# Two gated cross-attention layers with dense and mixture-of-experts feed-forward blocks

A Trainium2 kernel in raw Bass, and a series of changes to it. Each change is traced through the code, then its result is given.

The kernel updates 16 batch rows of 100 latents through two attention layers, L0 and L1, each followed by a gated feed-forward block, the second one a mixture of eight experts. Every attention loop runs `LOOPS` = 8 iterations over two contexts, which SP loads into the two halves of `raw` under `ctx_in0` and `ctx_in1`. In attention PE computes transposes, projection pieces and, from fp16 high and low parts, scores and value products; ACT does the exponentials and the high parts, DVE the maxima, the statistics and part of the low parts, and Pool the normalisation and the other low parts. All projection pieces and later the expert weight transposes share one PSUM bank, `side`, handed on by `piece_ready`, `piece_hi` and `piece_done` or by `w_turned`, `w_hi` and `w_lo`. All order between engines comes from counted semaphores, whose targets in the attention loops are computed from layer, iteration and step.

## The inputs

The reference program's inputs, by name, type and shape:

~~~text
x: float32 [16, 100, 128]
ctx_1024: float32 [16, 1444, 128]
g_xattn: float32 [2]
g_ffn: float32 [2]
L0_xattn_ln_m_w: float32 [128]
L0_xattn_ln_m_b: float32 [128]
L0_xattn_ln_l_w: float32 [128]
L0_xattn_ln_l_b: float32 [128]
L0_xattn_Wq: float32 [128, 512]
L0_xattn_Wkv: float32 [128, 1024]
L0_xattn_Wout: float32 [512, 128]
L0_ffn_weight: float32 [128, 128]
L0_ffn_aux_weight1: float32 [128, 128]
L0_ffn_aux_weight2: float32 [128, 128]
L0_ffn_bias: float32 [128]
L1_xattn_Wq: float32 [1024, 128]
L1_xattn_Wk: float32 [1024, 128]
L1_xattn_Wv: float32 [1024, 128]
L1_xattn_Wo: float32 [128, 1024]
L1_xattn_bo: float32 [128]
L1_ffn_W_in: float32 [128, 128]
L1_ffn_in_norm_w: float32 [128]
L1_ffn_Wr: float32 [8, 128]
L1_ffn_expert_bias: float32 [8]
L1_ffn_Wg: float32 [8, 512, 128]
L1_ffn_Wu: float32 [8, 512, 128]
L1_ffn_Wd: float32 [8, 128, 512]
L1_ffn_enorm_w: float32 [8, 128]
L1_ffn_out_norm_w: float32 [128]
L1_ffn_W_out: float32 [128, 128]
~~~

## The kernel

This version passes the check below. Parts that the changes do not touch are left out, as marked.

~~~python
from contextlib import ExitStack
import concourse.bass as bass
from concourse import mybir
F32 = mybir.dt.float32
F16 = mybir.dt.float16
ALU = mybir.AluOpType
ACT = mybir.ActivationFunctionType
AX = mybir.AxisListType
P = 128
B, NQ, C = 16, 100, 128
NK = 1444
KT = (NK + P - 1) // P
KLAST = NK - (KT - 1) * P
CH = NK // 4
DH = 64
LN_EPS = 1e-5
RMS_EPS = 1.1920928955078125e-07
E, FF = 8, 512
FT = FF // P
WSCALE = 256.0
GROUP = 4
class Layer:
# ... lines 23 to 53 left out
LOOPS = B // 2
class Count:
    def __init__(self, per0, per1, extra=0, credit=0):
        self.per = (per0, per1)
        self.base = (credit, credit + per0 * (LOOPS * L0.N + extra))
    def at(self, layer, i, n, k=0):
        per = self.per[layer.index]
        return i * (per * layer.N) + (self.base[layer.index] + per * n + k)
def flamingo_kernel(nc, a):
    ctx = ExitStack()
    with ctx:
        def sb(name, shape, dt=F32):
            return ctx.enter_context(nc.sbuf_tensor(name, shape, dt))
        def sem(name):
            return ctx.enter_context(nc.semaphore(name))
# ... lines 69 to 75 left out
        KW = (KT + 1) * P
        XThi = sb("XThi", [P, 2, KW], F16)
        XTlo = sb("XTlo", [P, 2, KW], F16)
        QW = L1.T * P
# ... lines 80 to 85 left out
        ZT = sb("ZT", [P, 2, QW])
# ... lines 87 to 126 left out
        LATC = slice(KT * P, KT * P + NQ)
        wraw = sb("wraw", [P, 48, C])
        wT = sb("wT", [P, 20, C])
        score = ctx.enter_context(nc.psum_tensor("score", [P, 4, 512], F32))
        turn = ctx.enter_context(nc.psum_tensor("turn", [P, 2, 512], F32))
        vbank = ctx.enter_context(nc.psum_tensor("vbank", [P, 512], F32))
        side = ctx.enter_context(nc.psum_tensor("side", [P, 512], F32))
        S = {n: sem(n) for n in """waited down_copied null_ready score_copied var_ready rstd_ready ms_ready coef_ready acc_ready act_ready ahi_ready alo_ready coef_step ctx_in0 ctx_in1 down_ready dve_chain
# ... lines 135 to 151 left out
        class PieceCount:
            def __init__(self, kinds):
                def n(seq):
                    return sum(s[0] in kinds for s in seq)
                self.kinds = kinds
                self.loop = (n(L0.flat), n(L1.flat))
                self.pro = (n(L0.prologue), n(L1.prologue))
                self.start = (0, self.pro[0] + LOOPS * self.loop[0] + n(L0.tail))
            def prologue(self, layer, m):
                return self.start[layer.index] + sum(s[0] in self.kinds for s in layer.prologue[:m])
            def at(self, layer, i, m):
                done = sum(s[0] in self.kinds for s in (layer.flat + layer.tail)[:m])
                return i * self.loop[layer.index] + (self.start[layer.index] + self.pro[layer.index] + done)
        every = PieceCount("ZOQX")
        split = PieceCount("QX")
        def operands_complete(layer, par):
            last = [m for m, s in enumerate(layer.flat) if s[0] in "QX" and s[1] == par]
            return max(last) + 1
        PREPARED = B + 1
        def prepared(layer, i, ahead, per=1):
            return i * (2 * per) + (PREPARED * layer.index + ahead + 1) * per
        def loaded(layer, i, ahead):
            return i * 32 + ((LOOPS + 1) * layer.index + ahead // 2 + 1) * 32
        GLUE = B // GROUP
        CHUNKS, UNITS = 8, 8 * FT
        NORM_PARAMS, PARAMS = 6, 6
        FIRST_WEIGHTS, WEIGHTS = 3, 10
        def half(block, h):
            return block[(h % 2) * DH:(h % 2 + 1) * DH, :]
        def fold_groups():
            def turns(src, dst):
                return (0, wT[:, dst:dst + 4, :], 1.0, [(wraw[:, src + s, :], None) for s in range(4)])
# ... lines 184 to 197 left out
        FOLD = fold_groups()
        FOLDS = len(FOLD)
        FIRST_FOLDS = 3 + 2 * L0.heads // GROUP
        def qcols(k):
            return slice(k * GROUP * NQ, (k + 1) * GROUP * NQ)
        block = ctx.enter_context(nc.Block())
        @block.sync
        def _(sp):
            def row(v):
                return v.rearrange("(a c) -> a c", a=1)
            def small_param(dst, src, done):
                sp.dma_start(dst, row(a[src]).to_broadcast([P, dst.shape[1]])).then_inc(S[done], 16)
            def load(src, par):
                full = src[0:(KT - 1) * P, :].rearrange("(t p) c -> p t c", p=P)
                sp.dma_start(raw[:, par, 0:KT - 1, :], full).then_inc(S[f"ctx_in{par}"], 16)
                sp.dma_start(raw[:KLAST, par, KT - 1, :], src[(KT - 1) * P:NK, :]).then_inc(S[f"ctx_in{par}"], 16)
# ... lines 214 to 216 left out
            for at, n, src in ((0, 4, a["L0_xattn_Wq"].rearrange("c (k e) -> c k e", e=P)),
                               (4, 8, a["L0_xattn_Wkv"].rearrange("c (k e) -> c k e", e=P)),
                               (12, 4, a["L0_xattn_Wout"].rearrange("(k e) c -> e k c", e=P))):
                sp.dma_start(wraw[:, at:at + n, :], src).then_inc(S["first_weights_in"], 16)
            small_param(gin[:, 0:2], "g_xattn", "norm_params_in")
            small_param(gin[:, 2:4], "g_ffn", "norm_params_in")
# ... lines 223 to 225 left out
            for at, n, src in ((16, 8, a["L1_xattn_Wq"].rearrange("(k e) c -> e k c", e=P)),
                               (24, 8, a["L1_xattn_Wk"].rearrange("(k e) c -> e k c", e=P)),
                               (32, 8, a["L1_xattn_Wv"].rearrange("(k e) c -> e k c", e=P)),
                               (40, 8, a["L1_xattn_Wo"].rearrange("c (k e) -> c k e", e=P))):
                sp.dma_start(wraw[:, at:at + n, :], src).then_inc(S["weights_in"], 16)
            for s, w in enumerate(("L0_ffn_weight", "L0_ffn_aux_weight1", "L0_ffn_aux_weight2",
                                   "L1_ffn_W_in", "L1_ffn_W_out")):
# ... lines 233 to 240 left out
            for L in (L0, L1):
                if L is L1:
                    sp.wait_ge(S["values_done"], prepared(L0, LOOPS - 1, 2))
                    sp.wait_ge(S["piece_done"], every.at(L0, LOOPS - 1, len(L0.flat + L0.tail)))
                    load(c[0], 0)
                load(c[1], 1)
                with sp.Fori(0, LOOPS - 1) as i:
                    for par in range(2):
                        sp.wait_ge(S["values_done"], prepared(L, i, par))
                        sp.sem_inc(S["waited"], 1)
                        m = operands_complete(L, 1) if par else 0
                        sp.wait_ge(S["piece_done"], every.at(L, i, m))
                        sp.sem_inc(S["waited"], 1)
                        load(c[bass.ds(2 * i + 2 + par, 1), :, :].rearrange("a k c -> (a k) c"), par)
                sp.wait_ge(S["values_done"], prepared(L, LOOPS - 1, 0))
                sp.wait_ge(S["piece_done"], every.at(L, LOOPS - 1, 0))
                load(c[0], 0)
                if L.lat:
                    sp.wait_ge(S["values_done"], prepared(L, LOOPS - 1, 1))
                    sp.wait_ge(S["piece_done"], every.at(L, LOOPS - 1, operands_complete(L, 1)))
                    load(c[1], 1)
            def load_expert(ep, e):
                for at, src in ((0, a["L1_ffn_Wg"][bass.ds(e, 1)].rearrange("a (k p) d -> p (a k) d", p=P)),
                                (4, a["L1_ffn_Wu"][bass.ds(e, 1)].rearrange("a (k p) d -> p (a k) d", p=P)),
                                (8, a["L1_ffn_Wd"][bass.ds(e, 1)].rearrange("a o (k p) -> o (a k) p", p=P))):
                    at += ep * 3 * FT
                    sp.dma_start(wraw[:, at:at + FT, :], src).then_inc(S[f"moe_in{ep}"], 16)
            sp.wait_ge(S["fold_done"], FOLDS)
            load_expert(0, 0)
            load_expert(1, 1)
            with sp.Fori(0, E // 2 - 1) as i:
                for ep in range(2):
                    sp.wait_ge(S["w_lo"], i * 6 + 3 * (ep + 1))
                    sp.sem_inc(S["waited"], 1)
                    load_expert(ep, 2 * i + 2 + ep)
            sp.wait_ge(S["w_lo"], 3 * (E - 1))
            load_expert(0, 0)
            sp.wait_ge(S["moe_in0"], 48 * (E // 2 + 1))
# ... lines 279 to 282 left out
        def _(pool):
            pool.sem_inc(S["alo_ready"], 1)
            nc.gpsimd.memset(raw[:, :, KT - 1, :], 0.0).then_inc(S["pad_ready"], 1)
            nc.gpsimd.memset(ident[:, :], 0.0).then_inc(S["ident_ready"], 1)
            pool.wait_ge(S["ident_ready"], 1)
            nc.gpsimd.affine_select(out=ident[:, :], in_=ident[:, :], compare_op=ALU.not_equal, fill=1.0, base=0,
# ... lines 289 to 302 left out
            def prepare(L, i, ahead, bq):
                par = ahead % 2
                X = raw[:, par, :, :]
                done = prepared(L, i, ahead)
                if L.lat:
                    pool.wait_ge(S["stats_ready"], done)
                    nc.gpsimd.tensor_tensor(rstd_k[:, :], var_k[:, :], minus_half[:, 0:KT], ALU.pow).then_inc(S["scaled"], 1)
                    pool.wait_ge(S["scaled"], prepared(L, i, ahead, 3) - 2)
                    pool.sem_inc(S["waited"], 1)
                    for t in range(KT):
# ... lines 313 to 331 left out
            def power(n):
                pool.wait_ge(S["var_ready"], n)
                nc.gpsimd.tensor_tensor(small[:NQ, 2, :], small[:NQ, 1, :], minus_half[:NQ, :],
                                        ALU.pow).then_inc(S["rstd_ready"], 1)
# ... lines 336 to 364 left out
        def _(pe):
# ... lines 366 to 390 left out
            def glue_transposes(n):
                for k in range(GLUE):
                    pe.wait_ge(S["xq_ready"], n * GLUE + k + 1)
                    for s in range(GROUP):
                        b = k * GROUP + s
                        last = tr(score[:, k, s * NQ:(s + 1) * NQ], xq[:NQ, b, :], ident[:NQ, :NQ])
                    last.then_inc(S["glue_T_ready"], 1)
# ... lines 398 to 401 left out
            def attention(L):
# ... lines 403 to 446 left out
                def turn_group(i, n, k):
                    pe.wait_ge(S["exp_done"], exp_c.at(L, i, n))
                    pe.wait_ge(S["pt_lo"], ptlo_c.at(L, i, n, k - 1))
                    for s in range(min(GROUP, L.KT - k * GROUP)):
                        kt = k * GROUP + s
                        last = tr(turn[:, (n * L.groups + k) % 2, s * P:(s + 1) * P],
                                  prob[:, (n - 1) % 2, kt * P:(kt + 1) * P], ident[:, :])
                    last.then_inc(S["turned"], 1)
                def values(i, n, kts):
                    q, vp = n % 2, (n - 2) // L.T % 2
                    if kts[0] == 0:
                        pe.wait_ge(S["z_scaled"], z_c.at(L, i, n))
                        pe.wait_ge(S["pt_lo"], ptlo_c.at(L, i, n))
                    for kt in kts:
                        ph, pl = (w[:, q, kt * P:(kt + 1) * P] for w in (PThi, PTlo))
                        mm(vbank[:, 0:C], ph, Xhi[:, vp, kt, :], start=(kt == 0), stop=False)
                        mm(vbank[:, 0:C], ph, Xlo[:, vp, kt, :], start=False, stop=False)
                        last = mm(vbank[:, 0:C], pl, Xhi[:, vp, kt, :], start=False, stop=(kt == L.KT - 1))
                    if kts[-1] == L.KT - 1:
                        last.then_inc(S["v_ready"], 1)
                def step(i, n, m):
                    cuts = [range(0, 4), range(4, 9), range(9, L.KT)]
                    early = L.early
                    for c in range(4):
                        if n < L.N:
                            scores(i, n, c)
                        if n <= L.N and c % 2:
                            turn_group(i, n, c // 2)
                        if c == 1:
                            pe.wait_ge(S["z_scaled"], z_c.at(L, i, n))
                            piece(i, every.at(L, i, m), "Z", None, (n - 3) % 2, None)
                    if n <= L.N + 1:
                        values(i, n, cuts[0])
                    if n <= L.N:
                        for k in range(2, early):
                            turn_group(i, n, k)
                    for kind, par, k in L.sched[n][1:]:
                        m += 1
                        if kind == "X":
                            if L.lat:
                                pe.wait_ge(S["normed"], prepared(L, i, 2 - par))
                            else:
                                pe.wait_ge(S[f"ctx_in{par}"], loaded(L, i, 2 - par))
                        piece(i, every.at(L, i, m), kind, par, k, 2 * i + (2 - par) if kind == "Q" else None)
                    if n <= L.N + 1:
                        values(i, n, cuts[1])
                    if n <= L.N:
                        for k in range(early, L.groups):
                            turn_group(i, n, k)
                    if n <= L.N + 1:
                        values(i, n, cuts[2])
                    return m + 1
# ... lines 499 to 505 left out
            glue_transposes(1)
            pe.wait_ge(S["glue_T_done"], 2 * GLUE)
            def token_matmul(weights):
                for k in range(GLUE):
                    for s in range(GROUP):
                        b = k * GROUP + s
                        last = mm(score[:NQ, k, s * P:(s + 1) * P], xqT[:, b * NQ:(b + 1) * NQ], weights,
                                  start=True, stop=True)
                    last.then_inc(S["token_mm"], 1)
            token_matmul(Wf[:, 1, :])
            glue_transposes(2)
            pe.wait_ge(S["glue_T_done"], 3 * GLUE)
            attention(L1)
            glue_transposes(3)
            pe.wait_ge(S["glue_T_done"], 4 * GLUE)
            token_matmul(WsmT[:, 1, :])
            glue_transposes(4)
            pe.wait_ge(S["glue_T_done"], 5 * GLUE)
            for b in range(B):
                last = mm(vbank[:NQ, b * E:(b + 1) * E], xqT[:, b * NQ:(b + 1) * NQ], WsmT[:, 3, 0:E],
                          start=True, stop=True)
            last.then_inc(S["logits_ready"], 1)
            def turn_weights(ep, k, value, arrived):
                pe.wait_ge(S[f"moe_in{ep}"], arrived)
                pe.wait_ge(S["w_lo"], value)
                for s in range(FT):
                    last = tr(side[:, s * P:(s + 1) * P], wraw[:, (ep * 3 + k) * FT + s, :], ident[:, :])
                last.then_inc(S["w_turned"], 1)
            for k in range(3):
                turn_weights(0, k, k, 48)
            pe.wait_ge(S["h_split"], 1)
            with pe.Fori(0, E // 2) as i:
                for J in range(CHUNKS + 1):
                    for f in range(FT):
                        if J < CHUNKS:
                            ep, j, u = J // 4, J % 4, J * FT + f
                            if u % (4 * FT) == 0:
                                pe.wait_ge(S["w_lo"], i * 6 + 3 * ep + 3)
                            pe.wait_ge(S["act_ready"], i * UNITS + u + 1)
                            cols = slice(j * 4 * NQ, (j + 1) * 4 * NQ)
                            for w in range(2):
                                out = score[:, (u % 2) * 2 + w, 0:4 * NQ]
                                wh, wl = (v[:, ep, w, f * P:(f + 1) * P] for v in (wThi, wTlo))
                                mm(out, wh, hThi[:, cols], start=True, stop=False)
                                mm(out, wh, hTlo[:, cols], start=False, stop=False)
                                last = mm(out, wl, hThi[:, cols], start=False, stop=True)
                            last.then_inc(S["gu_ready"], 1)
                        if J >= 1:
                            D, s = J - 1, f
                            ep = D // 4
                            if s == 0:
                                pe.wait_ge(S["alo_ready"], i * UNITS + D * FT + FT + 1)
                                pe.wait_ge(S["down_copied"], i * CHUNKS + D + 1)
                            toks = slice(s * NQ, (s + 1) * NQ)
                            out = turn[:NQ, D % 2, s * P:(s + 1) * P]
# ... lines 561 to 571 left out
            glue_transposes(5)
            pe.wait_ge(S["glue_T_done"], 6 * GLUE)
            token_matmul(WsmT[:, 2, :])
        @block.scalar
        def _(act):
# ... lines 577 to 580 left out
            act.wait_ge(S["norm_params_in"], 16 * NORM_PARAMS)
            fn(gt[:, :], gin[:, :], ACT.Tanh).then_inc(S["gates_tanh"], 1)
            act.wait_ge(S["gates_tanh"], 1)
            for n, group in enumerate(FOLD):
                act.wait_ge(S["fold_ready"], n + 1)
                _, dst, scale, _ = group
                src = score[:, n % 4, :].rearrange("p (s c) -> p s c", c=P)
                fn(dst, src, ACT.Copy, scale=scale).then_inc(S["fold_done"], 1)
            act.wait_ge(S["small_ready"], 1)
            fn(WsmT[:, 0:3, :], side[:, 0:3 * P].rearrange("p (s c) -> p s c", c=P), ACT.Copy)
            fn(WsmT[:, 3, 0:E], side[:, 3 * P:3 * P + E], ACT.Copy).then_inc(S["small_done"], 1)
            for s in range(2):
                act.wait_ge(S["small_ready"], 2 + s)
                fn(Wf[:, s, :], side[:, 0:P], ACT.Copy).then_inc(S["small_done"], 1)
            def glue_copies(n):
                for k in range(GLUE):
                    act.wait_ge(S["glue_T_ready"], n * GLUE + k + 1)
                    fn(xqT[:, qcols(k)], score[:, k, 0:GROUP * NQ], ACT.Copy).then_inc(S["glue_T_done"], 1)
            glue_copies(0)
            act.wait_ge(S["glue_T_done"], GLUE)
            act.wait_ge(S["null_ready"], 1)
            def attention(L):
                def split_hi(kind, par, k, value):
                    act.wait_ge(S["piece_ready"], value)
                    if kind == "Q":
                        fn(QThi[:, par, qcols(k)], side[:, 0:GROUP * NQ], ACT.Copy).then_inc(S["piece_hi"], 1)
                    else:
                        cols = slice(k * GROUP * P, (k + 1) * GROUP * P)
                        fn(XThi[:, par, cols], side[:, :], ACT.Copy).then_inc(S["piece_hi"], 1)
                def values_hi(i, ahead, bq):
                    par = ahead % 2
                    if L.lat:
                        act.wait_ge(S["normed"], prepared(L, i, ahead))
                        fn(Xhi[:NQ, par, KT, :], xq[:NQ, bass.ds(bq, 1), :].rearrange("p a c -> p (a c)"), ACT.Copy)
                        fn(XThi[:, par, LATC], xqT[:, bass.ds(bq * NQ, NQ)], ACT.Copy)
                    else:
                        act.wait_ge(S[f"ctx_in{par}"], loaded(L, i, ahead))
                    fn(Xhi[:, par, 0:KT, :], raw[:, par, :, :], ACT.Copy).then_inc(S["values_hi"], 1)
                act.wait_ge(S["zeros_ready"], 1)
                for m, (kind, par, k) in enumerate(L.prologue):
                    if m == L.qgroups:
                        values_hi(0, 0, 0)
                    split_hi(kind, par, k, every.prologue(L, m) + 1)
                def step(i, n, m):
                    def pt_hi(groups):
                        for k in groups:
                            act.wait_ge(S["turned"], turned_c.at(L, i, n, k + 1))
                            if k == 0:
                                act.wait_ge(S["v_ready"], v_c.at(L, i, n))
                            w = min(GROUP, L.KT - k * GROUP) * P
                            fn(PThi[:, (n - 1) % 2, k * GROUP * P:k * GROUP * P + w],
                               turn[:, (n * L.groups + k) % 2, 0:w], ACT.Copy).then_inc(S["pt_hi"], 1)
                    if n <= L.N:
                        pt_hi(range(L.early))
                    for kind, par, k in L.sched[n]:
                        if kind in "QX":
                            split_hi(kind, par, k, every.at(L, i, m) + 1)
                        m += 1
                    if n < L.N:
                        p = n % 2
                        act.wait_ge(S["negm_ready"], negm_c.at(L, i, n, 1))
                        for s, cols in enumerate((slice(0, NK), LATC)[:L.sums]):
                            last = fn(prob[:, p, cols], prob[:, p, cols], ACT.Exp, bias=negm[:, p:p + 1],
                                      accum_out=lsum[:, p, s:s + 1])
                        last.then_inc(S["exp_done"], 1)
                    if n <= L.N:
                        pt_hi(range(L.early, L.groups))
                    if n <= L.N + 1:
                        act.wait_ge(S["v_ready"], v_c.at(L, i, n, 1))
                        act.wait_ge(S["rinv_ready"], rinv_c.at(L, i, n))
                        fn(Zs[:, n % 2, :], vbank[:, 0:C], ACT.Copy, scale=rinv[:, n % 2:n % 2 + 1]).then_inc(S["z_scaled"], 1)
                    if n < L.N and n % L.T == L.values_at:
                        ahead = n // L.T + 1
                        values_hi(i, ahead, 2 * i + ahead)
                    return m
                with act.Fori(0, LOOPS) as i:
                    m = 0
                    for n in range(L.N):
                        m = step(i, n, m)
                for n in range(L.N, L.N + 3):
                    m = step(LOOPS - 1, n, m)
            attention(L0)
            glue_copies(1)
            for k in range(GLUE):
                act.wait_ge(S["ffn_biased"], k + 1)
                fn(tmp[:NQ, k * GROUP:(k + 1) * GROUP, :], tmp[:NQ, k * GROUP:(k + 1) * GROUP, :],
                   ACT.Tanh).then_inc(S["ffn_tanh"], 1)
            glue_copies(2)
            attention(L1)
            glue_copies(3)
            glue_copies(4)
            act.wait_ge(S["glue_T_done"], 5 * GLUE)
            fn(hThi[:, 0:B * NQ], xqT[:, 0:B * NQ], ACT.Copy).then_inc(S["h_hi"], 1)
            act.wait_ge(S["route_ready"], 1)
            fn(route[:NQ, 5, :], route[:NQ, 4, :], ACT.Exp).then_inc(S["route_exp"], 1)
            def weights_hi(ep, k, value):
                act.wait_ge(S["w_turned"], value)
                fn(wThi[:, ep, k, :], side[:, :], ACT.Copy, scale=WSCALE).then_inc(S["w_hi"], 1)
            for k in range(3):
                weights_hi(0, k, k + 1)
            with act.Fori(0, E // 2) as i:
                for J in range(CHUNKS + 2):
                    for f in range(FT):
                        if J < CHUNKS:
                            u = J * FT + f
                            act.wait_ge(S["gu_ready"], i * UNITS + u + 1)
                            fn(sil[:, u % 2, :], score[:, (u % 2) * 2, 0:4 * NQ], ACT.Silu,
                               scale=1.0 / WSCALE).then_inc(S["sil_ready"], 1)
                        if J >= 2 and f < 2:
                            D = J - 2
                            if f == 0:
                                act.wait_ge(S["down_ready"], i * CHUNKS + D + 3)
                                act.wait_ge(S["acc_ready"], i * CHUNKS + D + 1)
                                fn(dsb[:NQ, D % 2, :, :], turn[:NQ, D % 2, :].rearrange("p (s c) -> p s c", c=C),
                                   ACT.Copy).then_inc(S["down_copied"], 1)
                                act.wait_ge(S["down_copied"], i * CHUNKS + D + 3)
                            for s in (2 * f, 2 * f + 1):
# ... lines 698 to 706 left out
        def _(dve):
            v = nc.vector
            chain, norms = [0], [0]
            def link(ins):
                chain[0] += 1
                ins.then_inc(S["dve_chain"], 1)
                dve.wait_ge(S["dve_chain"], chain[0])
# ... lines 714 to 718 left out
            def over(vec):
                return vec.unsqueeze(1).to_broadcast([NQ, B, C])
            s1, s2, s3, s4 = (small[:NQ, k, :] for k in (1, 2, 3, 4))
            mean, var = mvx[:NQ, :, 0], mvx[:NQ, :, 1]
            def norm_stats(src, before):
                for k in range(GLUE):
                    before(k)
                    for b in range(k * GROUP, (k + 1) * GROUP):
                        last = v.bn_stats(stat6[:NQ, b, :], src(b))
                link(last)
                for b in range(B):
                    last = v.bn_aggr(mvx[:NQ, b, :], stat6[:NQ, b, :])
                link(last)
            def ask_power(ins):
                ins.then_inc(S["var_ready"], 1)
                norms[0] += 1
            def apply(src, scale, weight=None):
                for k in range(GLUE):
                    for b in range(k * GROUP, (k + 1) * GROUP):
                        if weight is None:
                            last = v.tensor_scalar(xq[:NQ, b, :], src(b), mvx[:NQ, b, 0:1], scale[:, b:b + 1],
                                                   ALU.subtract, ALU.mult)
                        else:
                            last = v.scalar_tensor_tensor(out=xq[:NQ, b, :], in0=src(b), scalar=scale[:, b:b + 1],
                                                          in1=weight[:NQ, :], op0=ALU.mult, op1=ALU.mult)
                    last.then_inc(S["xq_ready"], 1)
            def layer_norm(src, before=lambda k: None):
                norm_stats(src, before)
                ask_power(v.tensor_scalar(s1, var, LN_EPS, None, ALU.add))
                dve.wait_ge(S["rstd_ready"], norms[0])
                apply(src, s2)
            def rms_norm(src, weight, before=lambda k: None):
                norm_stats(src, before)
                link(v.tensor_tensor(s3, mean, mean, ALU.mult))
                ask_power(v.scalar_tensor_tensor(out=s1, in0=var, scalar=RMS_EPS, in1=s3, op0=ALU.add, op1=ALU.add))
                dve.wait_ge(S["rstd_ready"], norms[0])
                apply(src, s2, weight)
            def row_stats(L, i, ahead, part):
                par = ahead % 2
                if part == 0:
                    dve.wait_ge(S[f"ctx_in{par}"], loaded(L, i, ahead))
                for t in range(5 * part, min(5 * part + 5, KT)):
                    last = v.bn_stats(stat6[:, t, :], raw[:, par, t, :])
                if part == 2:
                    last.then_inc(S["stat_step"], 1)
            def stats(L, i, ahead):
                done = prepared(L, i, ahead)
                dve.wait_ge(S["stat_step"], prepared(L, i, ahead, 2) - 1)
                dve.sem_inc(S["waited"], 1)
                for t in range(KT):
                    last = v.bn_aggr(mv[:, t, :], stat6[:, t, :])
                last.then_inc(S["stat_step"], 1)
                dve.wait_ge(S["stat_step"], prepared(L, i, ahead, 2))
                dve.wait_ge(S["normed"], done - 1)
                v.tensor_scalar(nmean_k[:, :], mv[:, :, 0], -1.0, None, ALU.mult)
                v.tensor_scalar(var_k[:, :], mv[:, :, 1], LN_EPS, None, ALU.add).then_inc(S["stats_ready"], 1)
            xv = x[:NQ, 1:, :]
            def latents(b):
                return x[:NQ, b + 1, :]
            dve.wait_ge(S["x_in"], 16)
            norm_stats(latents, lambda k: None)
            ask_power(v.tensor_scalar(s1, var, LN_EPS, None, ALU.add))
            for part in range(3):
                row_stats(L0, 0, 0, part)
            dve.wait_ge(S["rstd_ready"], 1)
            link(v.tensor_copy(s4, s2))
            link(v.tensor_tensor(s3, var, s4, ALU.mult))
            link(v.tensor_tensor(s3, s3, s4, ALU.mult))
            ask_power(v.tensor_scalar(s1, s3, LN_EPS, None, ALU.add))
            stats(L0, 0, 0)
# ... lines 789 to 795 left out
            for k in range(GLUE):
                part = xq[:NQ, k * GROUP:(k + 1) * GROUP, :]
                wk, bk = (w[:NQ, :].unsqueeze(1).to_broadcast([NQ, GROUP, C]) for w in (lnlw, lnlb))
                link(v.tensor_tensor(part, part, wk, ALU.mult))
                v.tensor_tensor(part, part, bk, ALU.add).then_inc(S["xq_ready"], 1)
            v.memset(prob[:, 1, 0:NK], 0.0)
            v.memset(Xhi[:, 1, 0:KT, :], 0.0)
# ... lines 803 to 805 left out
            v.memset(ZT[:, 1, :], 0.0)
            v.memset(Zs[:, :, :], 0.0)
            v.memset(x[:, 0, :], 0.0)
            v.memset(rinv[:, :], 1.0)
            v.memset(lsum[:, :, :], 1.0).then_inc(S["null_ready"], 1)
            dve.wait_ge(S["zeros_ready"], 1)
            row_stats(L0, 0, 1, 0)
            dve.wait_ge(S["params_in"], 16 * PARAMS)
            dve.wait_ge(S["gates_tanh"], 1)
            link(v.tensor_scalar(obias[:, :], obias[:, :], gt[:, 1:2], None, ALU.mult))
            def attention(L):
                def split_lo(kind, par, k, value):
                    dve.wait_ge(S["piece_hi"], value)
                    if kind == "Q":
                        v.tensor_tensor(QTlo[:, par, qcols(k)], side[:, 0:GROUP * NQ], QThi[:, par, qcols(k)],
                                        ALU.subtract).then_inc(S["piece_done"], 1)
                    else:
                        cols = slice(k * GROUP * P, (k + 1) * GROUP * P)
                        v.tensor_tensor(XTlo[:, par, cols], side[:, :], XThi[:, par, cols],
                                        ALU.subtract).then_inc(S["piece_done"], 1)
                for m, (kind, par, k) in enumerate(L.prologue):
                    split_lo(kind, par, k, split.prologue(L, m) + 1)
                def copy_max(n, banks, cols, part):
                    out = prob[:, n % 2, cols]
                    if len(banks.shape) == 3:
                        out = out.rearrange("p (b c) -> p b c", b=2)
                    return v.tensor_scalar(out, banks, 1.0, None, ALU.mult, ALU.max, accum_out=mx[:, n % 2, part:part + 1])
                def pt_lo(i, n, k):
                    dve.wait_ge(S["pt_hi"], pthi_c.at(L, i, n, k + 1))
                    w = min(GROUP, L.KT - k * GROUP) * P
                    out = slice(k * GROUP * P, k * GROUP * P + w)
                    v.tensor_tensor(PTlo[:, (n - 1) % 2, out], turn[:, (n * L.groups + k) % 2, 0:w],
                                    PThi[:, (n - 1) % 2, out], ALU.subtract).then_inc(S["pt_lo"], 1)
                def step(i, n, m):
                    p, q = n % 2, (n - 1) % 2
                    if n < L.N:
                        dve.wait_ge(S["score_ready"], score_c.at(L, i, n, 1))
                        copy_max(n, score[:, 0:2, 0:CH], slice(0, 2 * CH), 0).then_inc(S["score_copied"], 1)
                    _, par, k = L.sched[n][0]
                    dve.wait_ge(S["piece_ready"], every.at(L, i, m) + 1)
                    v.tensor_copy(ZT[:, par, k * P:(k + 1) * P], side[:, 0:P]).then_inc(S["piece_done"], 1)
                    if n <= L.N:
                        pt_lo(i, n, 0)
                    if n < L.N:
                        dve.wait_ge(S["score_ready"], score_c.at(L, i, n, 2))
                        last = copy_max(n, score[:, 2:4, 0:CH], slice(2 * CH, NK), 1)
                        if L.lat:
                            last = copy_max(n, score[:, 3, CH:CH + NQ], LATC, 2)
                        last.then_inc(S["score_copied"], 1)
                        dve.wait_ge(S["score_copied"], copied_c.at(L, i, n, 2))
                        v.reduce_max(negm[:, p:p + 1], mx[:, p, 0:L.maxes], AX.X, negate=True).then_inc(S["negm_ready"], 1)
                    if n <= L.N:
                        for k in range(1, L.early):
                            pt_lo(i, n, k)
                    for kind, par, k in L.sched[n][1:]:
                        m += 1
                        if kind in "QX":
                            split_lo(kind, par, k, split.at(L, i, m) + 1)
                        else:
                            dve.wait_ge(S["piece_ready"], every.at(L, i, m) + 1)
                            xb = x[:NQ, bass.ds(2 * i + k, 1), :].rearrange("p a c -> p (a c)")
                            v.tensor_tensor(xb, side[:NQ, 0:C], xb, ALU.add).then_inc(S["piece_done"], 1)
                    if n <= L.N:
                        dve.wait_ge(S["z_scaled"], z_c.at(L, i, n))
                        dve.wait_ge(S["exp_done"], exp_c.at(L, i, n))
                        src = lsum[:, q, 0:1]
                        if L.sums > 1:
                            v.tensor_tensor(lall[:, q:q + 1], lsum[:, q, 0:1], lsum[:, q, 1:2], ALU.add).then_inc(S["sum_ready"], 1)
                            dve.wait_ge(S["sum_ready"], i * L.N + (n + 1))
                            src = lall[:, q:q + 1]
                        v.reciprocal(rinv[:, q:q + 1], src).then_inc(S["rinv_ready"], 1)
                        if L.lat and n < L.N:
                            t, ahead = n % L.T, n // L.T + 1
                            if t < 2:
                                row_stats(L, i, ahead, t + 1)
                            if t == 1:
                                stats(L, i, ahead)
                            if t == L.T - 1:
                                row_stats(L, i, ahead + 1, 0)
                        for k in range(L.early, L.groups):
                            pt_lo(i, n, k)
                    return m + 1
                with dve.Fori(0, LOOPS) as i:
                    m = 0
                    for n in range(L.N):
                        m = step(i, n, m)
                for n in range(L.N, L.N + 3):
                    m = step(LOOPS - 1, n, m)
            attention(L0)
            dve.wait_ge(S["piece_done"], every.at(L0, LOOPS - 1, len(L0.flat + L0.tail)))
            dve.wait_ge(S["values_done"], prepared(L0, LOOPS - 1, 2))
            layer_norm(latents)
            for k in range(GLUE):
                part = tmp[:NQ, k * GROUP:(k + 1) * GROUP, :]
                dve.wait_ge(S["token_mm"], k + 1)
                ps = score[:NQ, k, :].rearrange("p (s c) -> p s c", c=C)
                v.tensor_tensor(part, ps, fbias[:NQ, :].unsqueeze(1).to_broadcast([NQ, GROUP, C]),
                                ALU.add).then_inc(S["ffn_biased"], 1)
            def ffn_out(k):
                part = tmp[:NQ, k * GROUP:(k + 1) * GROUP, :]
                xk = xv[:, k * GROUP:(k + 1) * GROUP, :]
                dve.wait_ge(S["ffn_tanh"], k + 1)
                link(v.scalar_tensor_tensor(out=xk, in0=part, scalar=gt[:NQ, 2:3], in1=xk, op0=ALU.mult, op1=ALU.add))
            layer_norm(latents, ffn_out)
            dve.wait_ge(S["xq_ready"], 3 * GLUE)
            link(v.tensor_tensor(xv, xv, over(obias[:NQ, :]), ALU.add))
            attention(L1)
            dve.wait_ge(S["piece_done"], every.at(L1, LOOPS - 1, len(L1.flat + L1.tail)))
            layer_norm(latents)
            rms_norm(lambda b: score[:NQ, b // GROUP, b % GROUP * C:(b % GROUP + 1) * C], innw,
                     lambda k: dve.wait_ge(S["token_mm"], GLUE + k + 1))
            dve.wait_ge(S["h_hi"], 1)
            v.tensor_tensor(hTlo[:, 0:B * NQ], xqT[:, 0:B * NQ], hThi[:, 0:B * NQ], ALU.subtract).then_inc(S["h_split"], 1)
            R = [route[:NQ, k, :].rearrange("p (b e) -> p b e", e=E) for k in range(8)]
            st = [small[:NQ, k, :] for k in range(8)]
            def each(s):
                return s.unsqueeze(2).to_broadcast([NQ, B, E])
            io = iota8[:NQ, :].unsqueeze(1).to_broadcast([NQ, B, E])
# ... lines 924 to 940 left out
            dve.wait_ge(S["route_exp"], 1)
            link(v.tensor_tensor(R[5], R[5], R[2], ALU.mult))
            link(v.reduce_sum(st[0], R[5], AX.X))
            link(v.reciprocal(st[1], st[0]))
            link(v.tensor_tensor(R[0], R[5], each(st[1]), ALU.mult))
            link(v.memset(tmp[:NQ, :, :], 0.0))
            def weights_lo(ep, k, value):
                dve.wait_ge(S["w_hi"], value)
                v.scalar_tensor_tensor(out=wTlo[:, ep, k, :], in0=side[:, :], scalar=WSCALE, in1=wThi[:, ep, k, :],
                                       op0=ALU.mult, op1=ALU.subtract).then_inc(S["w_lo"], 1)
            for k in range(3):
                weights_lo(0, k, k + 1)
            with dve.Fori(0, E // 2) as i:
                for J in range(CHUNKS + 3):
                    for f in range(FT):
                        if J < CHUNKS:
                            u = J * FT + f
                            dve.wait_ge(S["sil_ready"], i * UNITS + u + 1)
                            dve.wait_ge(S["alo_ready"], i * UNITS + max(u, 1))
                            v.tensor_tensor(actf[:, u % 2, :], score[:, (u % 2) * 2 + 1, 0:4 * NQ], sil[:, u % 2, :],
                                            ALU.mult).then_inc(S["act_ready"], 1)
                            dve.wait_ge(S["act_ready"], i * UNITS + u + 3)
                            if f == 0:
                                dve.wait_ge(S["down_ready"], i * CHUNKS + J + 1)
                            v.tensor_copy(ahi[:, J % 2, f, :], actf[:, u % 2, :]).then_inc(S["ahi_ready"], 1)
                        if J >= 3:
# ... lines 967 to 970 left out
                            if f == 0:
                                dve.wait_ge(S["coef_ready"], i * CHUNKS + D + 1)
                                gate = route[:NQ, 0, :].rearrange("p (b e) -> p b e", e=E)[:, j * 4:(j + 1) * 4, bass.ds(e, 1)]
                                v.scalar_tensor_tensor(out=coef[:NQ, d, 2, :].unsqueeze(2),
                                                       in0=coef[:NQ, d, 1, :].unsqueeze(2), scalar=1.0 / WSCALE ** 2,
                                                       in1=gate, op0=ALU.mult, op1=ALU.mult).then_inc(S["coef_step"], 1)
                                dve.wait_ge(S["coef_step"], base + 1)
                            last = v.scalar_tensor_tensor(
# ... lines 979 to 994 left out
            for k in range(GLUE):
                dve.wait_ge(S["token_mm"], 2 * GLUE + k + 1)
                xk = xv[:, k * GROUP:(k + 1) * GROUP, :]
                last = v.scalar_tensor_tensor(out=xk, in0=score[:NQ, k, :].rearrange("p (s c) -> p s c", c=C),
                                              scalar=gt[:NQ, 3:4], in1=xk, op0=ALU.mult, op1=ALU.add)
            last.then_inc(S["x_final"], 1)
_INS = ['x', 'ctx_1024', 'g_xattn', 'g_ffn', 'L0_xattn_ln_m_w', 'L0_xattn_ln_m_b', 'L0_xattn_ln_l_w',
# ... lines 1002 to 1005 left out
_OUTS = [((B, NQ, C), 'float32')]
def kernel(**inputs):
# ... lines 1008 to 1013 left out
    for name in _INS:
        a = _np.ascontiguousarray(inputs[name])
        arrays[f"in_{name}_dram"] = a
        args[name] = nc.dram_tensor(f"in_{name}_dram", a.shape, _mybir.dt.from_np(a.dtype), kind="ExternalInput").ap()
    for i, (shape, dtype) in enumerate(_OUTS):
        dt = _mybir.dt.from_np(_np.dtype(dtype))
        args["out"] = nc.dram_tensor(f"out_{i}_dram", shape, dt, kind="ExternalOutput").ap()
# ... lines 1021 to 1024 left out
~~~

## The check

Each version is built for the chip and then run in the instruction-level simulator with its race detector on. The run must end, and the outputs must be finite and agree with the reference within bounds. A version can fail by a data race (a PSUM bank conflict among them), a semaphore race, a deadlock, NaN or inf, wrong values, a read of memory that it has not written, or a refusal by the build. The simulator fills memory that was never written with NaN and refuses most reads of bytes that still belong to an earlier tile.

## Change 1, to the kernel above

~~~diff
--- before.py
+++ after.py
@@ -171,6 +171,8 @@
         def prepared(layer, i, ahead, per=1):
             return i * (2 * per) + (PREPARED * layer.index + ahead + 1) * per
         def loaded(layer, i, ahead):
+            if ahead % 2:
+                return i * 32 + (LOOPS * layer.index + 1) * 32
             return i * 32 + ((LOOPS + 1) * layer.index + ahead // 2 + 1) * 32
         GLUE = B // GROUP
         CHUNKS, UNITS = 8, 8 * FT
@@ -255,10 +257,6 @@
                 sp.wait_ge(S["values_done"], prepared(L, LOOPS - 1, 0))
                 sp.wait_ge(S["piece_done"], every.at(L, LOOPS - 1, 0))
                 load(c[0], 0)
-                if L.lat:
-                    sp.wait_ge(S["values_done"], prepared(L, LOOPS - 1, 1))
-                    sp.wait_ge(S["piece_done"], every.at(L, LOOPS - 1, operands_complete(L, 1)))
-                    load(c[1], 1)
             def load_expert(ep, e):
                 for at, src in ((0, a["L1_ffn_Wg"][bass.ds(e, 1)].rearrange("a (k p) d -> p (a k) d", p=P)),
                                 (4, a["L1_ffn_Wu"][bass.ds(e, 1)].rearrange("a (k p) d -> p (a k) d", p=P)),
@@ -753,13 +751,13 @@
                 ask_power(v.scalar_tensor_tensor(out=s1, in0=var, scalar=RMS_EPS, in1=s3, op0=ALU.add, op1=ALU.add))
                 dve.wait_ge(S["rstd_ready"], norms[0])
                 apply(src, s2, weight)
-            def row_stats(L, i, ahead, part):
-                par = ahead % 2
-                if part == 0:
+            def row_stats(L, i, ahead, quarter):
+                par, each = ahead % 2, KT // 4
+                if quarter == 0:
                     dve.wait_ge(S[f"ctx_in{par}"], loaded(L, i, ahead))
-                for t in range(5 * part, min(5 * part + 5, KT)):
+                for t in range(quarter * each, (quarter + 1) * each):
                     last = v.bn_stats(stat6[:, t, :], raw[:, par, t, :])
-                if part == 2:
+                if quarter == 3:
                     last.then_inc(S["stat_step"], 1)
             def stats(L, i, ahead):
                 done = prepared(L, i, ahead)
@@ -769,7 +767,8 @@
                     last = v.bn_aggr(mv[:, t, :], stat6[:, t, :])
                 last.then_inc(S["stat_step"], 1)
                 dve.wait_ge(S["stat_step"], prepared(L, i, ahead, 2))
-                dve.wait_ge(S["normed"], done - 1)
+                if True:
+                    dve.wait_ge(S["normed"], done - 1)
                 v.tensor_scalar(nmean_k[:, :], mv[:, :, 0], -1.0, None, ALU.mult)
                 v.tensor_scalar(var_k[:, :], mv[:, :, 1], LN_EPS, None, ALU.add).then_inc(S["stats_ready"], 1)
             xv = x[:NQ, 1:, :]
@@ -778,8 +777,8 @@
             dve.wait_ge(S["x_in"], 16)
             norm_stats(latents, lambda k: None)
             ask_power(v.tensor_scalar(s1, var, LN_EPS, None, ALU.add))
-            for part in range(3):
-                row_stats(L0, 0, 0, part)
+            for quarter in range(4):
+                row_stats(L0, 0, 0, quarter)
             dve.wait_ge(S["rstd_ready"], 1)
             link(v.tensor_copy(s4, s2))
             link(v.tensor_tensor(s3, var, s4, ALU.mult))
@@ -809,7 +808,6 @@
             v.memset(rinv[:, :], 1.0)
             v.memset(lsum[:, :, :], 1.0).then_inc(S["null_ready"], 1)
             dve.wait_ge(S["zeros_ready"], 1)
-            row_stats(L0, 0, 1, 0)
             dve.wait_ge(S["params_in"], 16 * PARAMS)
             dve.wait_ge(S["gates_tanh"], 1)
             link(v.tensor_scalar(obias[:, :], obias[:, :], gt[:, 1:2], None, ALU.mult))
@@ -838,6 +836,10 @@
                                     PThi[:, (n - 1) % 2, out], ALU.subtract).then_inc(S["pt_lo"], 1)
                 def step(i, n, m):
                     p, q = n % 2, (n - 1) % 2
+                    if L.lat and n < L.N and n % L.T < 2:
+                        row_stats(L, i, n // L.T + 1, 2 * (n % L.T))
+                    if L.lat and n < L.N and n % L.T == 2:
+                        stats(L, i, n // L.T + 1)
                     if n < L.N:
                         dve.wait_ge(S["score_ready"], score_c.at(L, i, n, 1))
                         copy_max(n, score[:, 0:2, 0:CH], slice(0, 2 * CH), 0).then_inc(S["score_copied"], 1)
@@ -874,16 +876,10 @@
                             dve.wait_ge(S["sum_ready"], i * L.N + (n + 1))
                             src = lall[:, q:q + 1]
                         v.reciprocal(rinv[:, q:q + 1], src).then_inc(S["rinv_ready"], 1)
-                        if L.lat and n < L.N:
-                            t, ahead = n % L.T, n // L.T + 1
-                            if t < 2:
-                                row_stats(L, i, ahead, t + 1)
-                            if t == 1:
-                                stats(L, i, ahead)
-                            if t == L.T - 1:
-                                row_stats(L, i, ahead + 1, 0)
                         for k in range(L.early, L.groups):
                             pt_lo(i, n, k)
+                    if L.lat and n < L.N and n % L.T < 2:
+                        row_stats(L, i, n // L.T + 1, 2 * (n % L.T) + 1)
                     return m + 1
                 with dve.Fori(0, LOOPS) as i:
                     m = 0
~~~

The change splits row_stats into four quarters issued over two attention steps, moves stats to the third step, drops the trailing reload of c[1], and gives loaded a separate count for odd ahead. Two things are to be checked: whether loaded's odd count matches the loads issued on ctx_in1 in both layers, and whether stats raises stats_ready before any engine DVE depends on must wait for normed.

`load` issues two DMAs of 16, so each load with `par` = 1 adds 32 to `ctx_in1`. Each layer now issues `load(c[1], 1)` once and seven `par == 1` loads in `sp.Fori(0, LOOPS - 1)`, which makes 8 = `LOOPS`. At `i` = 7 the odd count is 256 in L0 and 512 in L1, the last load of each layer. In the loop `row_stats` and `values_hi` receive only `n // L.T + 1`, which is 1 or 2, as is PE's `2 - par`, so no odd caller needs a further refill. The quarters take 3 tiles each, 12 in all, and of them only `quarter == 3` increments `stat_step`.

`stats` moves from inside step 1 to the top of step 2. Its old place already stood behind `pt_lo(i, n, 0)` and every `split_lo` of step 1. The only waits added in front of it are the late `pt_lo` groups of step 1. PE issues their turns after step 1's pieces and before step 2's, and ACT issues step 1's `pt_hi(range(L.early, L.groups))` before its next `values_hi`. So the move puts no further `normed` wait ahead of `stats_ready`, and no circle arises.

Verdict: it passes the check.

Result: the version passed the check.

## Change 2, to the kernel above

~~~diff
--- before.py
+++ after.py
@@ -516,23 +516,24 @@
             glue_transposes(2)
             pe.wait_ge(S["glue_T_done"], 3 * GLUE)
             attention(L1)
+            def turn_weights(ep, k, value, arrived):
+                pe.wait_ge(S[f"moe_in{ep}"], arrived)
+                pe.wait_ge(S["w_lo"], value)
+                for s in range(FT):
+                    last = tr(side[:, s * P:(s + 1) * P], wraw[:, (ep * 3 + k) * FT + s, :], ident[:, :])
+                last.then_inc(S["w_turned"], 1)
+            turn_weights(0, 0, 0, 48)
+            turn_weights(0, 1, 1, 48)
             glue_transposes(3)
             pe.wait_ge(S["glue_T_done"], 4 * GLUE)
             token_matmul(WsmT[:, 1, :])
+            turn_weights(0, 2, 2, 48)
             glue_transposes(4)
             pe.wait_ge(S["glue_T_done"], 5 * GLUE)
             for b in range(B):
                 last = mm(vbank[:NQ, b * E:(b + 1) * E], xqT[:, b * NQ:(b + 1) * NQ], WsmT[:, 3, 0:E],
                           start=True, stop=True)
             last.then_inc(S["logits_ready"], 1)
-            def turn_weights(ep, k, value, arrived):
-                pe.wait_ge(S[f"moe_in{ep}"], arrived)
-                pe.wait_ge(S["w_lo"], value)
-                for s in range(FT):
-                    last = tr(side[:, s * P:(s + 1) * P], wraw[:, (ep * 3 + k) * FT + s, :], ident[:, :])
-                last.then_inc(S["w_turned"], 1)
-            for k in range(3):
-                turn_weights(0, k, k, 48)
             pe.wait_ge(S["h_split"], 1)
             with pe.Fori(0, E // 2) as i:
                 for J in range(CHUNKS + 1):
@@ -550,8 +551,8 @@
                                 mm(out, wh, hTlo[:, cols], start=False, stop=False)
                                 last = mm(out, wl, hThi[:, cols], start=False, stop=True)
                             last.then_inc(S["gu_ready"], 1)
-                        if J >= 1:
-                            D, s = J - 1, f
+                        for s in ((), (0,), (1,), (2, 3))[f] if J >= 1 else ():
+                            D = J - 1
                             ep = D // 4
                             if s == 0:
                                 pe.wait_ge(S["alo_ready"], i * UNITS + D * FT + FT + 1)
@@ -667,17 +668,18 @@
                    ACT.Tanh).then_inc(S["ffn_tanh"], 1)
             glue_copies(2)
             attention(L1)
+            def weights_hi(ep, k, value):
+                act.wait_ge(S["w_turned"], value)
+                fn(wThi[:, ep, k, :], side[:, :], ACT.Copy, scale=WSCALE).then_inc(S["w_hi"], 1)
+            weights_hi(0, 0, 1)
+            weights_hi(0, 1, 2)
             glue_copies(3)
+            weights_hi(0, 2, 3)
             glue_copies(4)
             act.wait_ge(S["glue_T_done"], 5 * GLUE)
             fn(hThi[:, 0:B * NQ], xqT[:, 0:B * NQ], ACT.Copy).then_inc(S["h_hi"], 1)
             act.wait_ge(S["route_ready"], 1)
             fn(route[:NQ, 5, :], route[:NQ, 4, :], ACT.Exp).then_inc(S["route_exp"], 1)
-            def weights_hi(ep, k, value):
-                act.wait_ge(S["w_turned"], value)
-                fn(wThi[:, ep, k, :], side[:, :], ACT.Copy, scale=WSCALE).then_inc(S["w_hi"], 1)
-            for k in range(3):
-                weights_hi(0, k, k + 1)
             with act.Fori(0, E // 2) as i:
                 for J in range(CHUNKS + 2):
                     for f in range(FT):
@@ -742,15 +744,17 @@
                             last = v.scalar_tensor_tensor(out=xq[:NQ, b, :], in0=src(b), scalar=scale[:, b:b + 1],
                                                           in1=weight[:NQ, :], op0=ALU.mult, op1=ALU.mult)
                     last.then_inc(S["xq_ready"], 1)
-            def layer_norm(src, before=lambda k: None):
+            def layer_norm(src, before=lambda k: None, meanwhile=lambda: None):
                 norm_stats(src, before)
                 ask_power(v.tensor_scalar(s1, var, LN_EPS, None, ALU.add))
+                meanwhile()
                 dve.wait_ge(S["rstd_ready"], norms[0])
                 apply(src, s2)
-            def rms_norm(src, weight, before=lambda k: None):
+            def rms_norm(src, weight, before=lambda k: None, meanwhile=lambda: None):
                 norm_stats(src, before)
                 link(v.tensor_tensor(s3, mean, mean, ALU.mult))
                 ask_power(v.scalar_tensor_tensor(out=s1, in0=var, scalar=RMS_EPS, in1=s3, op0=ALU.add, op1=ALU.add))
+                meanwhile()
                 dve.wait_ge(S["rstd_ready"], norms[0])
                 apply(src, s2, weight)
             def row_stats(L, i, ahead, part):
@@ -911,9 +915,14 @@
             link(v.tensor_tensor(xv, xv, over(obias[:NQ, :]), ALU.add))
             attention(L1)
             dve.wait_ge(S["piece_done"], every.at(L1, LOOPS - 1, len(L1.flat + L1.tail)))
-            layer_norm(latents)
+            def weights_lo(ep, k, value):
+                dve.wait_ge(S["w_hi"], value)
+                v.scalar_tensor_tensor(out=wTlo[:, ep, k, :], in0=side[:, :], scalar=WSCALE, in1=wThi[:, ep, k, :],
+                                       op0=ALU.mult, op1=ALU.subtract).then_inc(S["w_lo"], 1)
+            layer_norm(latents, meanwhile=lambda: weights_lo(0, 0, 1))
+            weights_lo(0, 1, 2)
             rms_norm(lambda b: score[:NQ, b // GROUP, b % GROUP * C:(b % GROUP + 1) * C], innw,
-                     lambda k: dve.wait_ge(S["token_mm"], GLUE + k + 1))
+                     lambda k: dve.wait_ge(S["token_mm"], GLUE + k + 1), meanwhile=lambda: weights_lo(0, 2, 3))
             dve.wait_ge(S["h_hi"], 1)
             v.tensor_tensor(hTlo[:, 0:B * NQ], xqT[:, 0:B * NQ], hThi[:, 0:B * NQ], ALU.subtract).then_inc(S["h_split"], 1)
             R = [route[:NQ, k, :].rearrange("p (b e) -> p b e", e=E) for k in range(8)]
@@ -944,12 +953,6 @@
             link(v.reciprocal(st[1], st[0]))
             link(v.tensor_tensor(R[0], R[5], each(st[1]), ALU.mult))
             link(v.memset(tmp[:NQ, :, :], 0.0))
-            def weights_lo(ep, k, value):
-                dve.wait_ge(S["w_hi"], value)
-                v.scalar_tensor_tensor(out=wTlo[:, ep, k, :], in0=side[:, :], scalar=WSCALE, in1=wThi[:, ep, k, :],
-                                       op0=ALU.mult, op1=ALU.subtract).then_inc(S["w_lo"], 1)
-            for k in range(3):
-                weights_lo(0, k, k + 1)
             with dve.Fori(0, E // 2) as i:
                 for J in range(CHUNKS + 3):
                     for f in range(FT):
~~~

The change moves the first expert's weight turning and splitting up among the norms after attention(L1), and regroups the down matmuls within each chunk. Two things are to be checked: whether DVE's last attention read of side is complete before turn_weights writes side, and whether the waits on w_turned, w_hi and w_lo form no cycle with the glue and norm waits in the new program orders.

In the tail of `attention(L1)`, DVE's `v.tensor_tensor(xb, side[:NQ, 0:C], xb, ALU.add)` reads `side` after `piece_ready` and then raises `piece_done`. PE's next work is `turn_weights(0, 0, 0, 48)`: four transposes that fill all 512 columns of `side`. They wait for `w_lo` >= 0, true from the start, and for `moe_in0` >= 48. That load follows SP's L1 waits on `piece_done`, none of which goes past `operands_complete(L, 1)` of the last iteration, short of the tail. So DVE's add is ordered after its piece, but nothing orders it before the transposes. PE can write the bank during the read. The Trainium skill (PSUM — Partial Sum Buffer) calls two engines in one bank and quadrant a collision with wrong data.

The second place holds. The first turn leads through `w_hi` 1 to `w_lo` 1, which frees the second turn before `glue_transposes(3)`. `weights_lo(0, 1, 2)` stands before DVE's `token_mm` wait and frees the third. The unordered reuse of `side` is the fault.

Verdict: it fails with a data race.

Result: the version failed with a data race.

~~~text
PsumBankConflict: PSUM bank conflict (core 0): DVE READ(side) and the earlier PE WRITE(side) both use PSUM bank 7, partitions 0-31, and nothing orders them: the earlier instruction is PE instruction #21851 and engine DVE is only synchronized with PE instructions through #21847. Two engines may not access one 2048-byte PSUM bank within the same 32-partition quadrant at the same time, reads included and whether or not their bytes overlap (here partitions 0-127 on PE and 0-99 on DVE): the bank is one single-ported RAM per partition and the hardware does not arbitrate. On trn2 the NEFF runs to completion and NRT reports TRAINIUM_NC_ERROR_TYPE_PSUM_COLLISION (NRT_EXEC_COMPLETED_WITH_ERR, code 1004), a colliding read can return corrupted data and a colliding Activation or DVE write is mostly dropped; measured for every pairing of a PE write, an Activation read or write and a DVE read or write in one block, clean across quadrants and across banks. Order the two with a semaphore wait, or put them on different banks. (neuron-cc's scheduler fences such pairs, in a pass concourse does not run; Tile serializes the accesses to each PSUM bank.)
[cut]
~~~

## Change 3, to the kernel above

~~~diff
--- before.py
+++ after.py
@@ -516,23 +516,25 @@
             glue_transposes(2)
             pe.wait_ge(S["glue_T_done"], 3 * GLUE)
             attention(L1)
+            def turn_weights(ep, k, value, arrived):
+                pe.wait_ge(S[f"moe_in{ep}"], arrived)
+                pe.wait_ge(S["w_lo"], value)
+                for s in range(FT):
+                    last = tr(side[:, s * P:(s + 1) * P], wraw[:, (ep * 3 + k) * FT + s, :], ident[:, :])
+                last.then_inc(S["w_turned"], 1)
+            pe.wait_ge(S["piece_done"], every.at(L1, LOOPS - 1, len(L1.flat + L1.tail)))
+            turn_weights(0, 0, 0, 48)
+            turn_weights(0, 1, 1, 48)
             glue_transposes(3)
             pe.wait_ge(S["glue_T_done"], 4 * GLUE)
             token_matmul(WsmT[:, 1, :])
+            turn_weights(0, 2, 2, 48)
             glue_transposes(4)
             pe.wait_ge(S["glue_T_done"], 5 * GLUE)
             for b in range(B):
                 last = mm(vbank[:NQ, b * E:(b + 1) * E], xqT[:, b * NQ:(b + 1) * NQ], WsmT[:, 3, 0:E],
                           start=True, stop=True)
             last.then_inc(S["logits_ready"], 1)
-            def turn_weights(ep, k, value, arrived):
-                pe.wait_ge(S[f"moe_in{ep}"], arrived)
-                pe.wait_ge(S["w_lo"], value)
-                for s in range(FT):
-                    last = tr(side[:, s * P:(s + 1) * P], wraw[:, (ep * 3 + k) * FT + s, :], ident[:, :])
-                last.then_inc(S["w_turned"], 1)
-            for k in range(3):
-                turn_weights(0, k, k, 48)
             pe.wait_ge(S["h_split"], 1)
             with pe.Fori(0, E // 2) as i:
                 for J in range(CHUNKS + 1):
@@ -550,8 +552,8 @@
                                 mm(out, wh, hTlo[:, cols], start=False, stop=False)
                                 last = mm(out, wl, hThi[:, cols], start=False, stop=True)
                             last.then_inc(S["gu_ready"], 1)
-                        if J >= 1:
-                            D, s = J - 1, f
+                        for s in ((), (0,), (1,), (2, 3))[f] if J >= 1 else ():
+                            D = J - 1
                             ep = D // 4
                             if s == 0:
                                 pe.wait_ge(S["alo_ready"], i * UNITS + D * FT + FT + 1)
@@ -667,17 +669,18 @@
                    ACT.Tanh).then_inc(S["ffn_tanh"], 1)
             glue_copies(2)
             attention(L1)
+            def weights_hi(ep, k, value):
+                act.wait_ge(S["w_turned"], value)
+                fn(wThi[:, ep, k, :], side[:, :], ACT.Copy, scale=WSCALE).then_inc(S["w_hi"], 1)
+            weights_hi(0, 0, 1)
+            weights_hi(0, 1, 2)
             glue_copies(3)
+            weights_hi(0, 2, 3)
             glue_copies(4)
             act.wait_ge(S["glue_T_done"], 5 * GLUE)
             fn(hThi[:, 0:B * NQ], xqT[:, 0:B * NQ], ACT.Copy).then_inc(S["h_hi"], 1)
             act.wait_ge(S["route_ready"], 1)
             fn(route[:NQ, 5, :], route[:NQ, 4, :], ACT.Exp).then_inc(S["route_exp"], 1)
-            def weights_hi(ep, k, value):
-                act.wait_ge(S["w_turned"], value)
-                fn(wThi[:, ep, k, :], side[:, :], ACT.Copy, scale=WSCALE).then_inc(S["w_hi"], 1)
-            for k in range(3):
-                weights_hi(0, k, k + 1)
             with act.Fori(0, E // 2) as i:
                 for J in range(CHUNKS + 2):
                     for f in range(FT):
@@ -742,15 +745,17 @@
                             last = v.scalar_tensor_tensor(out=xq[:NQ, b, :], in0=src(b), scalar=scale[:, b:b + 1],
                                                           in1=weight[:NQ, :], op0=ALU.mult, op1=ALU.mult)
                     last.then_inc(S["xq_ready"], 1)
-            def layer_norm(src, before=lambda k: None):
+            def layer_norm(src, before=lambda k: None, meanwhile=lambda: None):
                 norm_stats(src, before)
                 ask_power(v.tensor_scalar(s1, var, LN_EPS, None, ALU.add))
+                meanwhile()
                 dve.wait_ge(S["rstd_ready"], norms[0])
                 apply(src, s2)
-            def rms_norm(src, weight, before=lambda k: None):
+            def rms_norm(src, weight, before=lambda k: None, meanwhile=lambda: None):
                 norm_stats(src, before)
                 link(v.tensor_tensor(s3, mean, mean, ALU.mult))
                 ask_power(v.scalar_tensor_tensor(out=s1, in0=var, scalar=RMS_EPS, in1=s3, op0=ALU.add, op1=ALU.add))
+                meanwhile()
                 dve.wait_ge(S["rstd_ready"], norms[0])
                 apply(src, s2, weight)
             def row_stats(L, i, ahead, part):
@@ -911,9 +916,14 @@
             link(v.tensor_tensor(xv, xv, over(obias[:NQ, :]), ALU.add))
             attention(L1)
             dve.wait_ge(S["piece_done"], every.at(L1, LOOPS - 1, len(L1.flat + L1.tail)))
-            layer_norm(latents)
+            def weights_lo(ep, k, value):
+                dve.wait_ge(S["w_hi"], value)
+                v.scalar_tensor_tensor(out=wTlo[:, ep, k, :], in0=side[:, :], scalar=WSCALE, in1=wThi[:, ep, k, :],
+                                       op0=ALU.mult, op1=ALU.subtract).then_inc(S["w_lo"], 1)
+            layer_norm(latents, meanwhile=lambda: weights_lo(0, 0, 1))
+            weights_lo(0, 1, 2)
             rms_norm(lambda b: score[:NQ, b // GROUP, b % GROUP * C:(b % GROUP + 1) * C], innw,
-                     lambda k: dve.wait_ge(S["token_mm"], GLUE + k + 1))
+                     lambda k: dve.wait_ge(S["token_mm"], GLUE + k + 1), meanwhile=lambda: weights_lo(0, 2, 3))
             dve.wait_ge(S["h_hi"], 1)
             v.tensor_tensor(hTlo[:, 0:B * NQ], xqT[:, 0:B * NQ], hThi[:, 0:B * NQ], ALU.subtract).then_inc(S["h_split"], 1)
             R = [route[:NQ, k, :].rearrange("p (b e) -> p b e", e=E) for k in range(8)]
@@ -944,12 +954,6 @@
             link(v.reciprocal(st[1], st[0]))
             link(v.tensor_tensor(R[0], R[5], each(st[1]), ALU.mult))
             link(v.memset(tmp[:NQ, :, :], 0.0))
-            def weights_lo(ep, k, value):
-                dve.wait_ge(S["w_hi"], value)
-                v.scalar_tensor_tensor(out=wTlo[:, ep, k, :], in0=side[:, :], scalar=WSCALE, in1=wThi[:, ep, k, :],
-                                       op0=ALU.mult, op1=ALU.subtract).then_inc(S["w_lo"], 1)
-            for k in range(3):
-                weights_lo(0, k, k + 1)
             with dve.Fori(0, E // 2) as i:
                 for J in range(CHUNKS + 3):
                     for f in range(FT):
~~~

The change moves the first expert's weight preparation up among the norms after attention(L1), behind a PE wait on piece_done, and regroups the down matmuls. Two things are to be checked: whether the piece_done value awaited covers every attention access to side before turn_weights writes it, and whether the new orders of turn_weights, weights_hi and weights_lo leave no circular wait with the glue and norm steps.

`every` counts the kinds "ZOQX", so `every.at(L1, LOOPS - 1, len(L1.flat + L1.tail))` is the total through L1's last piece. Each piece raises `piece_done` once, at DVE's read of `side`: the `ZT` copy, the add into `xb`, or `split_lo`, which waits for `piece_hi` and so for ACT's read. PE awaits that total before its first weight transpose, so all these readers have finished. DVE raises the counts inside its own `attention(L1)`, so the wait ends.

The first turn needs `w_lo` 0. ACT's `weights_hi(0, 0, 1)` and DVE's `weights_lo(0, 0, 1)`, placed before the `rstd_ready` wait, give `w_lo` 1 and the second turn. ACT then enters `glue_copies(3)`, and DVE's `apply` feeds `glue_transposes(3)`. `weights_lo(0, 1, 2)` gives `w_lo` 2 before DVE waits for `token_mm`. PE issues `token_matmul`, then the third turn. `weights_hi(0, 2, 3)` precedes `glue_copies(4)`, and `weights_lo(0, 2, 3)` precedes the `apply` for `glue_transposes(4)`. The down matmuls keep the order s = 0, 1, 2, 3 with both waits at `s == 0`. No circle remains.

Verdict: it passes the check.

Result: the version passed the check.
